# A change to a kernel

A Trainium2 kernel in raw Bass. Each change is traced through the code before it is run; then its result is given, and at the end why.

## The inputs

The reference program's inputs, by name, type and shape:

~~~text
L0_attn_x: float32 [2, 512, 512]
L0_attn_Wq: float32 [512, 512]
L0_attn_Wk: float32 [512, 128]
L0_attn_Wv: float32 [512, 128]
L0_attn_Wo: float32 [512, 512]
L0_ffn_w1q: float32 [1376, 128]
L0_ffn_a1: float32 [2, 512]
L0_ffn_b1: float32 [1376, 2]
L0_ffn_w3q: float32 [1376, 128]
L0_ffn_a3: float32 [2, 512]
L0_ffn_b3: float32 [1376, 2]
L0_ffn_w2q: float32 [512, 344]
L0_ffn_a2: float32 [2, 1376]
L0_ffn_b2: float32 [512, 2]
L1_attn_wq: float32 [512, 4096]
L1_attn_wk: float32 [512, 1024]
L1_attn_wv: float32 [512, 1024]
L1_attn_wo: float32 [4096, 512]
L1_ffn_w_gate_up: float32 [2752, 512]
L1_ffn_w_down: float32 [512, 1376]
~~~

## The kernel

This version passes the check below. Parts that the changes do not touch are left out, as marked.

~~~python
from contextlib import ExitStack
import concourse.bass as bass
from concourse import mybir
F32 = mybir.dt.float32
F32R = mybir.dt.float32r
BF16 = mybir.dt.bfloat16
ALU = mybir.AluOpType
ACT = mybir.ActivationFunctionType
AX_X = mybir.AxisListType.X
P = 128
B, T, D = 2, 512, 512
KT = D // P
NT = B * T // P
QT = T // P
NG, HPG = 8, 4
HD0, HD1 = 16, 128
FF = 1376
# ... lines 18 to 24 left out
J_ALL = 10
class LayerNorm:
    RING = 3
    INVERSES = 5
    def __init__(self, nc, m, ctx, name, banks, folded=False, fresh=False, stats=False, first=0, count=NT, ring=RING,
                 row=None, turns=None, wrap=NT, to=None, parted=None):
        sb = lambda n, shape: ctx.enter_context(nc.sbuf_tensor(f"{name}_{n}", shape, F32))
        sem = lambda n: m.once(nc.alloc_semaphore(f"{name}_{n}"))
# ... lines 33 to 48 left out
        self.turned, self.hi_done, self.lo_done = sem("turned"), sem("hi_done"), sem("lo_done")
# ... lines 50 to 96 left out
    def rows(self, dve, t):
# ... lines 98 to 102 left out
        made = nc.vector.tensor_scalar(self.row[:, t % self.ring, :], m.x[:, x, :], self.mv[:, x, 0:1],
                                       self.rstd[:, x:x + 1], ALU.subtract, ALU.mult)
        if self.folded:
            made.then_inc(self.row_made, 1)
            dve.wait_ge(self.row_made, t + 1)
            made = nc.vector.tensor_reduce(self.quarter[:, t % self.ring, :],
                                           self.row[:, t % self.ring, :].rearrange("p (k n) -> p n k", k=KT), AX_X, ALU.add)
        made.then_inc(self.row_ready, 1)
    def low(self, dve, t):
        nc, m = self.nc, self.m
        dve.wait_ge(self.hi_done, t + 1)
        nc.vector.tensor_tensor(self.h_lo[:, :, self.tokens(t)],
                                self.bank[t % len(self.bank)][:, :].rearrange("p (k n) -> p k n", k=KT),
                                self.h_hi[:, :, self.tokens(t)].bitcast(F32), ALU.subtract).then_inc(self.lo_done, 1)
        if self.folded:
            dve.wait_ge(self.f_hi_done, t + 1)
            nc.vector.tensor_tensor(m.f_lo[:, self.tokens(t)], self.fbank[t % self.ring][:, 0:P],
                                    m.f_hi[:, self.tokens(t)].bitcast(F32), ALU.subtract).then_inc(self.lo_done, 1)
# ... lines 121 to 123 left out
    def high(self, act, t):
        nc, m = self.nc, self.m
        act.wait_ge(self.turned, t + 1)
        nc.scalar.activation(self.h_hi[:, :, self.tokens(t)],
                             self.bank[t % len(self.bank)][:, :].rearrange("p (k n) -> p k n", k=KT), ACT.Copy).then_inc(self.hi_done, 1)
        if self.folded:
            nc.scalar.activation(m.f_hi[:, self.tokens(t)], self.fbank[t % self.ring][:, 0:P],
                                 ACT.Copy).then_inc(self.f_hi_done, 1)
# ... lines 132 to 149 left out
def load_attention_piece(sp, m, inp, g, k):
# ... lines 151 to 156 left out
    src = inp[name].rearrange("(k p) n -> p k n", p=P)[:, :, col * P:(col + 1) * P]
# ... lines 158 to 164 left out
def load_feed_forward_piece(sp, m, inp, s, p):
    at, w = FF_TILES[s % len(FF_TILES)]
    if p == 2:
        src = inp["L1_down_t"][at:at + w, :]
    else:
        src = inp["L1_gate_up_t"].rearrange("(k p) n -> p k n", p=P)[:, :, FF * p + at:FF * p + at + w]
# ... lines 171 to 174 left out
def attention1(nc, m, inp, fresh, ahead):
# ... lines 176 to 185 left out
    LAST = 2 * NG - 1
    with ExitStack() as ctx:
        sb = lambda n, shape, dt=F32: ctx.enter_context(nc.sbuf_tensor(f"a1_{n}", shape, dt))
        ps = lambda n: ctx.enter_context(nc.psum_tensor(f"a1_{n}", [P, 512], F32))
        sem = lambda n: ctx.enter_context(nc.semaphore(f"a1_{n}"))
# ... lines 191 to 194 left out
        rot_a, rot_b = sb("rot_a", [P, 2, T]), sb("rot_b", [P, 2, T])
# ... lines 196 to 206 left out
        tables, stats_made = sem("tables"), sem("stats_made")
        scored, turned, pt_used, x_made, v_turned, outed = (sem(n) for n in (
            "scored", "turned", "pt_used", "x_made", "v_turned", "outed"))
        maxed, inverted, normed, ring_read, c_ready, rotated, v_ready, added = (
            sem(n) for n in ("maxed", "inverted", "normed", "ring_read", "c_ready", "rotated", "v_ready", "added"))
        exped, pt_hi_done, c_hi_done, v_read, p_hi_done, v_hi_done, w_hi_done, wo_hi_done = (sem(n) for n in (
            "exped", "pt_hi_done", "c_hi_done", "v_read", "p_hi_done", "v_hi_done", "w_hi_done", "wo_hi_done"))
        summed, p_ready, w_ready, wo_ready = (sem(n) for n in ("summed", "p_ready", "w_ready", "wo_ready"))
# ... lines 215 to 429 left out
        def _(dve):
# ... lines 431 to 439 left out
            def normalise(u, i, pair):
                dve.wait_ge(exped, 16 * u + 4 * i + 2 * (pair + 1))
                heads = slice(2 * pair, 2 * pair + 2)
# ... lines 443 to 448 left out
            def low(u, i, j):
                n = J_ALL * u + J_CUM[i] + j
                dve.wait_ge(pt_hi_done, n + 1)
                nc.vector.tensor_tensor(pt_lo[:, n % NPT, :], ring[n % 2][:, :],
                                        pt_hi[:, n % NPT, :].bitcast(F32), ALU.subtract).then_inc(ring_read, 1)
# ... lines 454 to 560 left out
        def _(act):
# ... lines 562 to 575 left out
            def high(u, i, j):
                n = J_ALL * u + J_CUM[i] + j
                act.wait_ge(turned, n + 1)
                if n >= NPT:
                    act.wait_ge(pt_used, n - NPT + 1)
                nc.scalar.activation(pt_hi[:, n % NPT, :], ring[n % 2][:, :], ACT.Copy).then_inc(pt_hi_done, 1)
# ... lines 582 to 605 left out
            def out_weights_high(g, h):
                slot, landed, count = piece(g, NC + h)
                act.wait_ge(landed, count)
                if g >= 1:
                    act.wait_ge(outed, (QT + HPG - 1) * (2 * g - 1) + QT + h)
                nc.scalar.activation(wo_hi[:, h, :], m.raw[:, slot, :], ACT.Copy).then_inc(wo_hi_done, 1)
# ... lines 612 to 621 left out
            for u in range(-1, 2 * NG):
                now, more = u >= 0, u + 1 < 2 * NG
                g, fresh_out = u // 2, now and u % 2 == 0
                late, early = u % 2 and 1 <= u < LAST, u % 2 == 0 and u + 2 < 2 * NG
# ... lines 626 to 704 left out
        def _(pool):
            def part_sum(u, c):
                pool.wait_ge(rotated, 5 * u + c + 1)
                nc.gpsimd.tensor_tensor(rot_a[:, c % 2, :], rot_a[:, c % 2, :], rot_b[:, c % 2, :],
                                        ALU.add).then_inc(summed, 1)
# ... lines 710 to 713 left out
            def weights_low(g, c):
                pool.wait_ge(w_hi_done, NC * g + c + 1)
                nc.gpsimd.tensor_tensor(w_lo[:, c, :, :], m.raw[:, piece(g, c)[0], :].rearrange("p (k n) -> p k n", k=KT),
                                        w_hi[:, c, :, :].bitcast(F32), ALU.subtract).then_inc(w_ready, 1)
# ... lines 718 to 723 left out
            for u in range(-1, 2 * NG):
                g, more = u // 2, u + 1 < 2 * NG
                late, early = u % 2 and 1 <= u < LAST, u % 2 == 0 and u + 2 < 2 * NG
# ... lines 727 to 730 left out
                if late:
# ... lines 732 to 753 left out
                    weights_low(g + 1, 4)
def twice(x):
    n = x.shape[1] // HD0
# ... lines 757 to 770 stand in the diff
def key_low(nc, m, t, rotated):
    at = NG * HPG * HD0
    return nc.gpsimd.tensor_tensor(m.k2[t][:, :, 2, :], rotated[:, at:at + NG * HD0].rearrange("p (g n) -> p g n", n=HD0),
                                   m.k2[t][:, :, 0, :].bitcast(F32), ALU.subtract)
def project0(nc, m, inp, fresh):
# ... lines 776 to 782 stand in the diff
        sb = lambda n, shape, dt=F32: ctx.enter_context(nc.sbuf_tensor(f"p0_{n}", shape, dt))
        ps = lambda n: ctx.enter_context(nc.psum_tensor(f"p0_{n}", [P, 512], F32))
        sem = lambda n: m.once(nc.alloc_semaphore(f"p0_{n}"))
# ... lines 786 to 799 stand in the diff
        def _(sp):
            def load_x(first, count):
                sp.dma_start(m.x[:, first:first + count, :], m.x_in[:, first:first + count, :]).then_inc(m.x_loaded[first], 16)
            def load_w(k):
                sp.dma_start(raw_w[:, k, :], w_v[:, k, :]).then_inc(loaded[k], 16)
            load_x(0, 1)
            load_x(1, 1)
            sp.dma_start(m.ident[:, :], inp["c_ident"]).then_inc(m.fetched, 16)
            for k in range(KT - 1):
                load_w(k)
            load_x(2, 2)
# ... lines 811 to 818 stand in the diff
            sp.dma_start(m.mask_t[:, :], inp["c_mask_t"]).then_inc(m.masks, 16)
        @block.tensor
        def _(pe):
# ... lines 822 to 828 left out
            halves = ((qbank, slice(0, QW)), (kvbank, slice(QW, W)))
            ln.turn(pe, 0)
            ln.turn(pe, 1)
            for k in range(KT - 1):
                pe.wait_ge(w_hi_done, k + 1)
# ... lines 834 to 838 left out
            for k in range(KT - 1):
                pe.wait_ge(w_ready, k + 1)
# ... lines 841 to 844 left out
            pe.wait_ge(w_hi_done, KT)
# ... lines 846 to 849 left out
            pe.wait_ge(w_ready, KT)
            for t in range(2):
                for bank, cols in halves:
                    low_pass(t, bank, cols, KT - 1).then_inc(made, 1)
            for t in range(2, NT):
                ln.wait(pe, t + 1)
                for bank, cols in halves:
                    if bank is kvbank:
                        pe.wait_ge(v_ready, t - 1)
                    elif t >= 3:
                        pe.wait_ge(q_rotated, t - 2)
# ... lines 861 to 863 left out
                    last.then_inc(made, 1)
                if t + 2 < NT:
                    ln.turn(pe, t + 2)
# ... lines 867 to 876 stand in the diff
                nc.scalar.activation(w_hi[:, k, :], raw_w[:, k, :], ACT.Copy).then_inc(w_hi_done, 1)
            ln.roots(act, 0)
# ... lines 879 to 886 left out
            ln.high(act, 3)
            for t in range(NT):
# ... lines 889 to 909 stand in the diff
                nc.vector.memset(m.vw[:, t, :, 1, 0:3:2, HD0 + 1:2 * HD0 + 1].bitcast(F32), 0.0)
                nc.vector.memset(m.q2[t][:, :, 3, :].bitcast(F32), 0.0)
# ... lines 912 to 914 left out
            ln.rows(dve, 0)
            ln.rows(dve, 1)
            fill(1)
            ln.low(dve, 0)
            fill(2)
            ln.low(dve, 1)
            for t in range(3, NT):
                fill(t)
            ln.variances(dve, 1)
            ln.inverses(dve, 1)
            ln.rows(dve, 2)
# ... lines 926 to 947 stand in the diff
                if t < 2:
                    ln.variances(dve, t + 2)
                    ln.inverses(dve, t + 2)
                    if t == 0:
                        ln.rows(dve, 4)
                if t == 1:
# ... lines 954 to 963 stand in the diff
                nc.gpsimd.memset(m.k2[t][:, :, 3, :].bitcast(F32), 1.0)
                nc.gpsimd.memset(m.vw[:, t, :, :, 1, :].bitcast(F32), 0.0)
            for t in range(QT):
                fill(t)
            for k in range(KT):
                pool.wait_ge(w_hi_done, k + 1)
                nc.gpsimd.tensor_tensor(w_lo[:, k, :], raw_w[:, k, :], w_hi[:, k, :].bitcast(F32),
# ... lines 971 to 982 stand in the diff
    PAIRS = NG // 2
    X2 = 2
    S_BANKS = [1, 2, 4, 4]
    M_ALL = X2 * J_ALL
    NS = 3
# ... lines 988 to 996 stand in the diff
    def live(u):
        return 0 <= u < NU
    done = m.hand_over()
    with ExitStack() as ctx:
        sb = lambda n, shape, dt=F32: ctx.enter_context(nc.sbuf_tensor(f"a0_{n}", shape, dt))
        ps = lambda n: ctx.enter_context(nc.psum_tensor(f"a0_{n}", [P, 512], F32))
        sem = lambda n: m.once(nc.alloc_semaphore(f"a0_{n}"))
# ... lines 1004 to 1010 left out
        head_sum = sb("head_sum", [P, HPG, X2, HD0])
        head = m.head
        raw_wo = head[:, QT:NT, :, :].rearrange("p t h n -> p t (h n)")
        c_hi, c_lo = sb("c_hi", [P, 2, KT, P], F32R), sb("c_lo", [P, 2, KT, P], F32R)
        score = [ps(f"score{k}") for k in range(NS)]
# ... lines 1016 to 1023 stand in the diff
            "a_loaded", "b_loaded", "b_hi_done", "b_ready"))
        m.w_loaded = [nc.alloc_semaphore(f"f0_w_loaded{n}") for n in range(2)]
        m.w_hi_done, m.w_ready = nc.alloc_semaphore("f0_w_hi_done"), nc.alloc_semaphore("f0_w_ready")
        stats_made = sem("stats_made")
        scored_by, turned_at = {}, {}
        keys_turned, q_turned, qm_turned, scored, t_scored, weighed, backed, c_turned, projected = (sem(n) for n in (
            "keys_turned", "q_turned", "qm_turned", "scored", "t_scored", "weighed", "backed", "c_turned", "projected"))
        keys_read, qm_read, score_read, parted, c_read, divided, head_ready, c_ready = (sem(n) for n in (
            "keys_read", "qm_read", "score_read", "parted", "c_read", "divided", "head_ready", "c_ready"))
        q_read, exped, p_hi_done, p_ready, wo_hi_done, wo_ready, c_hi_done = (sem(n) for n in (
            "q_read", "exped", "p_hi_done", "p_ready", "wo_hi_done", "wo_ready", "c_hi_done"))
        nc.clear_and_free_semaphores(done)
# ... lines 1036 to 1045 stand in the diff
            sp.wait_ge(qm_turned, QT * NU)
            for n in range(2):
                load_gate_up_part(sp, m, inp, n, m.w_loaded[n])
        @block.tensor
        def _(pe):
# ... lines 1051 to 1063 left out
            def turn_keys(u):
                if not live(u):
                    return
# ... lines 1067 to 1074 stand in the diff
                    last = nc.tensor.transpose(bank[:, r * P:(r + 1) * P], x.rearrange("p g s n -> p (g s n)"), m.ident[:, :])
                last.then_inc(keys_turned, 1)
            def turn_queries(u, i, again):
                if not live(u):
                    return
                b, p, n = u // PAIRS, u % PAIRS, QT * u + i
# ... lines 1081 to 1085 left out
                for r in range(HPG):
                    at = X2 * (HPG * p + r)
                    x = m.q2[b * QT + i][:, at:at + X2, :, :].bitcast(F32)
# ... lines 1089 to 1114 left out
            def turned_scores(u, i, x, j):
                if not live(u):
                    return
                mm = weight_at(u, i, x, j)
                if x == 0 and j == 0:
                    pe.wait_ge(qm_read, QT * u + i + 1)
                if mm >= 2:
                    pe.wait_ge(exped, mm - 1)
# ... lines 1123 to 1129 left out
            def weigh(u, i, x, j):
                if not live(u):
                    return
                mm, first, last = weight_at(u, i, x, j), x == 0 and j == 0, x == 1 and j == i
                pe.wait_ge(p_ready, mm + 1)
# ... lines 1135 to 1151 left out
            def turn_tile(t):
                pe.wait_ge(head_ready, QT * (PAIRS * (t // QT + 1) - 1) + t % QT + 1)
                claim_qkbank(c_ready, t + 1)
                for k in range(KT):
                    heads = slice(k * P // HD0, (k + 1) * P // HD0)
# ... lines 1157 to 1284 left out
        def _(dve):
# ... lines 1286 to 1304 left out
            def read_keys(u):
# ... lines 1306 to 1308 left out
                if u >= 2:
                    dve.wait_ge(t_scored, M_ALL * (u - 1))
# ... lines 1311 to 1330 left out
            def take_heads(u, i):
# ... lines 1332 to 1340 left out
                nc.vector.tensor_tensor(s, view[:, :, :, 0:HD0], s, ALU.add).then_inc(divided, 1)
                dve.wait_ge(divided, 3 * n + 3)
                if u == PAIRS and i == 0:
                    dve.wait_ge(wo_ready, KT)
                to = head[:, t, at:at + X2 * HPG, :].rearrange("p (x h) n -> p h x n", x=X2)
                nc.vector.tensor_tensor(to, s, r.unsqueeze(3).to_broadcast([P, HPG, X2, HD0]), ALU.mult).then_inc(head_ready, 1)
            def low(t):
                dve.wait_ge(c_hi_done, t + 1)
                nc.vector.tensor_tensor(c_lo[:, t % 2, :, :], qkbank[:, :].rearrange("p (k n) -> p k n", k=KT),
                                        c_hi[:, t % 2, :, :].bitcast(F32), ALU.subtract).then_inc(c_ready, 1)
            def add_tile(t):
                nc.vector.tensor_tensor(m.x[:, t, :], next_score()[:, :], m.x[:, t, :], ALU.add).then_inc(score_read, 1)
                dve.wait_ge(score_read, count["score"])
                nc.vector.bn_stats(m.stats[:, t, :], m.x[:, t, :]).then_inc(stats_made, 1)
            def make_row(t):
                if t:
                    dve.wait_ge(scored, turned_at[t - 1][1])
                nc.vector.tensor_scalar(next_ln.row[:, 0, :], m.x[:, t, :], next_ln.mv[:, t, 0:1], next_ln.rstd[:, t:t + 1],
                                        ALU.subtract, ALU.mult).then_inc(next_ln.row_ready, 1)
            def low_row(t):
                dve.wait_ge(next_ln.hi_done, t + 1)
                tok = next_ln.tokens(t)
                nc.vector.tensor_tensor(m.h_lo[:, :, tok], next_score()[:, :].rearrange("p (k n) -> p k n", k=KT),
                                        m.h_hi[:, :, tok].bitcast(F32), ALU.subtract).then_inc(score_read, 1)
            def low_rank_low():
# ... lines 1366 to 1376 stand in the diff
                maxima(u, 1, 0, 1)
                maxima(u, 1, 1, 0)
                maxima(u, 1, 1, 1)
# ... lines 1380 to 1387 stand in the diff
                    low(first)
                maxima(u, 2, 0, 2)
                maxima(u, 2, 0, 3)
                if tail:
                    low(QT)
                take_heads(u - 1, 2)
                if tail:
# ... lines 1395 to 1397 left out
                    low(QT + 1)
                    add_tile(QT + 1)
                    low_row(3)
# ... lines 1401 to 1408 stand in the diff
                if first is not None:
                    add_tile(first)
                if u == NU - 1:
# ... lines 1412 to 1415 left out
                if first is not None:
                    low(first + 1)
# ... lines 1418 to 1426 left out
                if tail:
                    add_tile(QT + 2)
                    low(QT + 3)
# ... lines 1430 to 1451 left out
        def _(act):
            def read_queries(u, i):
# ... lines 1454 to 1459 left out
                nc.scalar.activation(q_rows[:, :, :], qkbank[:, :].rearrange("p (h n) -> p h n", h=HPG),
                                     ACT.Copy).then_inc(q_read, 1)
            def exponentials(u, i, x, j):
                if not live(u):
                    return
                mm = weight_at(u, i, x, j)
                act.wait_ge(t_scored, mm + 1)
                if mm >= NE:
                    act.wait_ge(p_ready, mm - NE + 1)
                nc.scalar.activation(prob[:, mm % NE, :], turned[mm % 2][:, :], ACT.Exp).then_inc(exped, 1)
            def high(u, i, x, j):
                if not live(u):
                    return
                mm = weight_at(u, i, x, j)
                act.wait_ge(exped, mm + 1)
                if mm >= NP:
                    act.wait_ge(weighed, mm - NP + 1)
                nc.scalar.activation(p_hi[:, mm % NP, :], prob[:, mm % NE, :], ACT.Copy).then_inc(p_hi_done, 1)
            def high_row(t):
# ... lines 1479 to 1481 left out
                nc.scalar.activation(m.h_hi[:, :, tok], out[:, :].rearrange("p (k n) -> p k n", k=KT),
                                     ACT.Copy).then_inc(next_ln.hi_done, 1)
            def gate_up_high(n):
                act.wait_ge(m.w_loaded[n], 16)
                nc.scalar.activation(gate_up_part(m.w_both[:, 0, :, :], n), gate_up_raw(m, n), ACT.Copy).then_inc(m.w_hi_done, 1)
            def low_rank_high():
                act.wait_ge(m.b_loaded, 16 * 4)
                nc.scalar.activation(m.b_st[:, :], b_raw, ACT.Copy).then_inc(m.b_hi_done, 1)
# ... lines 1490 to 1501 stand in the diff
                    act.wait_ge(projected, t - 1)
                nc.scalar.activation(c_hi[:, t % 2, :, :], qkbank[:, :].rearrange("p (k n) -> p k n", k=KT),
                                     ACT.Copy).then_inc(c_hi_done, 1)
            for u in range(-1, NU + 1):
                first = 2 * (u - PAIRS - 1) if u in (PAIRS + 1, PAIRS + 2) else None
                ahead = 2 * (u - PAIRS) if u in (PAIRS, PAIRS + 1) else None
# ... lines 1508 to 1512 left out
                    low_rank_high()
                    tile_high(QT + 3)
# ... lines 1515 to 1522 stand in the diff
                high(u, 0, 1, 0)
                if first is not None:
# ... lines 1525 to 1536 left out
                read_queries(u + 1, 0)
                high(u, 2, 0, 0)
                if u == NU - 1:
# ... lines 1540 to 1553 stand in the diff
                exponentials(u, 3, 0, 0)
                high(u, 2, 1, 2)
                read_queries(u + 1, 1)
# ... lines 1557 to 1582 left out
        def _(pool):
            def put_maxima(u, i):
# ... lines 1585 to 1587 left out
                heads = m.q2[t][:, at:at + X2 * HPG, 3, :]
                both = nmax[:, i % 2, :, :].rearrange("p h x -> p (h x)")
                pool.wait_ge(score_read, scored_by[n])
                nc.gpsimd.tensor_copy(heads[:, :, 0], both).then_inc(parted, 1)
                pool.wait_ge(parted, 2 * n + 1)
                nc.gpsimd.tensor_tensor(heads[:, :, 1], both, heads[:, :, 0].bitcast(F32), ALU.subtract).then_inc(parted, 1)
# ... lines 1594 to 1605 left out
            for mm in range(M_ALL * NU):
                u, k = mm // M_ALL, mm % M_ALL
# ... lines 1608 to 1614 left out
                    put_maxima(u + 1, 1)
                pool.wait_ge(p_hi_done, mm + 1)
                if mm >= NP:
# ... lines 1618 to 1629 stand in the diff
                    nc.gpsimd.tensor_tensor(wo_lo[:, k, :], raw_wo[:, k, :], wo_hi[:, k, :].bitcast(F32),
                                            ALU.subtract).then_inc(wo_ready, 1)
            for n in range(2):
                pool.wait_ge(m.w_hi_done, n + 1)
                nc.gpsimd.tensor_tensor(gate_up_part(m.w_both[:, 1, :, :], n), gate_up_raw(m, n),
                                        gate_up_part(m.w_both[:, 0, :, :], n).bitcast(F32), ALU.subtract).then_inc(m.w_ready, 1)
# ... lines 1636 to 1639 left out
def load_gate_up_part(sp, m, inp, n, loaded):
    src = inp["L0_w13_t"].rearrange("p (s n) -> p s n", s=2)
    sp.dma_start(gate_up_raw(m, n), gate_up_part(src, n)).then_inc(loaded, 16)
def feed_forward0(nc, m, inp, ahead):
# ... lines 1644 to 1651 left out
    with ExitStack() as ctx:
        sb = lambda n, shape, dt=F32: ctx.enter_context(nc.sbuf_tensor(f"f0_{n}", shape, dt))
        ps = lambda n: ctx.enter_context(nc.psum_tensor(f"f0_{n}", [P, 512], F32))
        sem = lambda n: m.once(nc.alloc_semaphore(f"f0_{n}"))
# ... lines 1656 to 1673 left out
        cleared, a_hi_done, a_ready, loaded_a2, loaded_d = (sem(n) for n in (
            "cleared", "a_hi_done", "a_ready", "loaded_a2", "loaded_d"))
        w_loaded = m.w_loaded + [sem(f"w_loaded{n}") for n in range(EARLY, PARTS)]
        a2_hi_done, a2_ready, d_hi_done, d_ready = (sem(n) for n in ("a2_hi_done", "a2_ready", "d_hi_done", "d_ready"))
        f_made, f_hi_done, f_ready = sem("f_made"), sem("f_hi_done"), sem("f_ready")
        t_made, t_hi_done, t_read, gated, upped, silued, prodded = (sem(n) for n in (
            "t_made", "t_hi_done", "t_read", "gated", "upped", "silued", "prodded"))
        p_hi_done, p_ready, summed, z_hi_done, z_ready, s_made, s_hi_done, s_read, downed, added, stats_made = (sem(n) for n in (
# ... lines 1682 to 1692 left out
        def _(sp):
            for n in range(EARLY, PARTS):
                load_gate_up_part(sp, m, inp, n, w_loaded[n])
            sp.dma_start(a2_raw[:, :, :], inp["L0_a2"]).then_inc(loaded_a2, 16)
            sp.dma_start(d_raw[:, :, :], inp["L0_w2_t"].rearrange("(r p) n -> p r n", p=P)).then_inc(loaded_d, 16)
            if ahead:
                sp.wait_ge(m.w_ready, PARTS)
# ... lines 1700 to 1702 left out
        def _(act):
            def weights_high(n):
                act.wait_ge(w_loaded[n], 16)
                nc.scalar.activation(gate_up_part(w_hi, n), gate_up_raw(m, n), ACT.Copy).then_inc(m.w_hi_done, 1)
            def f_high(b):
                act.wait_ge(f_made, b + 1)
                nc.scalar.activation(m.f_hi[:, b * T:(b + 1) * T], fold(b)[:, :], ACT.Copy).then_inc(f_hi_done, 1)
            def s_high(b):
                act.wait_ge(s_made, NM * (b + 1))
                nc.scalar.activation(s_st[:, b, :], tbank[:, :], ACT.Copy, scale=0.5).then_inc(s_hi_done, 1)
# ... lines 1713 to 1718 left out
            def product_high(k):
# ... lines 1720 to 1722 left out
                nc.scalar.activation(p_hi[:, k % NPS, :], prod[:, k % NPR, :], ACT.Copy).then_inc(p_hi_done, 1)
            def z_high(b, r):
                act.wait_ge(summed, 3 * (NR * b + r) + 3)
                if b:
                    act.wait_ge(downed, 1)
                nc.scalar.activation(z_hi[:, r, :], quarters[:, (NR * b + r) % 2, :], ACT.Copy).then_inc(z_hi_done, 1)
            act.wait_ge(cleared, 1)
            nc.scalar.activation(all_groups(a_st[:, :, :], 2 * R), repeated(m.a_raw[:, :, :]), ACT.Copy).then_inc(a_hi_done, 1)
            ln.roots(act)
            f_high(0)
            for b in range(B):
                for n in range(NM):
                    silu(b, n)
                    if b == 0 and n == 0:
                        act.wait_ge(loaded_a2, 16)
                        act.wait_ge(cleared, 2)
                        nc.scalar.activation(all_groups(a2_st[:, :, :], R), repeated(a2_raw[:, :, :]),
                                             ACT.Copy).then_inc(a2_hi_done, 1)
# ... lines 1741 to 2016 left out
def feed_forward1(nc, m, inp, fresh, x_out):
# ... lines 2018 to 2020 left out
    with ExitStack() as ctx:
        sb = lambda n, shape, dt=F32: ctx.enter_context(nc.sbuf_tensor(f"f1_{n}", shape, dt))
        ps = lambda n: ctx.enter_context(nc.psum_tensor(f"f1_{n}", [P, 512], F32))
        sem = lambda n: ctx.enter_context(nc.semaphore(f"f1_{n}"))
# ... lines 2025 to 2032 left out
        w_hi_done, w_ready, gated, upped, silued, prodded, z_hi_done, z_ready, downed = (sem(n) for n in (
# ... lines 2034 to 2105 left out
        def _(act):
            def weights_high(s, p):
                n = 3 * s + p
                act.wait_ge(m.loaded[n % NRAW], 16 * (m.loads_before[n % NRAW] + n // NRAW + 1))
# ... lines 2110 to 2114 left out
                nc.scalar.activation(piece(w_hi, s, p), piece(raw, s, p), ACT.Copy).then_inc(w_hi_done, 1)
# ... lines 2116 to 2125 left out
            for s in range(ALL):
# ... lines 2127 to 2139 left out
                nc.scalar.activation(z_hi[0:w, s % 2, :], prod[0:w, s % 2, :], ACT.Copy).then_inc(z_hi_done, 1)
        @block.vector
        def _(dve):
            def add_out(b):
                for t in range(QT):
                    dve.wait_ge(finished, QT * b + t + 1)
                    xt = m.x[:, QT * b + t, :]
                    nc.vector.tensor_tensor(xt, out[t][:, :], xt, ALU.add).then_inc(added, 1)
            ln.parts(dve)
            for s in range(ALL):
# ... lines 2150 to 2154 left out
                nc.vector.tensor_tensor(prod[0:w, s % 2, :], act_g[0:w, s % 2, :], ubank[s % 2][0:w, :],
                                        ALU.mult).then_inc(prodded, 1)
# ... lines 2157 to 2163 left out
        def _(pool):
            for s in range(ALL):
                for p in range(3):
                    pool.wait_ge(w_hi_done, 3 * s + p + 1)
                    nc.gpsimd.tensor_tensor(piece(w_lo, s, p), piece(raw, s, p), piece(w_hi, s, p).bitcast(F32),
                                            ALU.subtract).then_inc(w_ready, 1)
def program(nc, inp, out, phases=("attn0", "ffn0", "attn1", "ffn1")):
    with ExitStack() as ctx:
        sb = lambda n, shape, dt=F32: ctx.enter_context(nc.sbuf_tensor(n, shape, dt))
        sem = lambda n: ctx.enter_context(nc.semaphore(n))
# ... lines 2174 to 2179 left out
        pairs = [sem(f"x_loaded{k}") for k in range(NT // 2 + 1)]
        m.x_loaded = pairs[0:2] + [pairs[t // 2 + 1] for t in range(2, NT)]
        m.fetched, m.masks, m.stored = sem("fetched"), sem("masks"), sem("stored")
# ... lines 2183 to 2185 left out
        m.h_hi, m.h_lo = sb("h_hi", [P, KT, NT * P], F32R), sb("h_lo", [P, KT, NT * P], F32R)
        m.raw = sb("raw", [P, NRAW, 512])
        m.loaded, m.loads_before = [sem(f"loaded{k}") for k in range(NRAW)], [0] * NRAW
        first_half = ExitStack()
        fsb = lambda n, shape, dt=F32: first_half.enter_context(nc.sbuf_tensor(n, shape, dt))
        m.f_hi, m.f_lo = fsb("f_hi", [P, NT * P], F32R), fsb("f_lo", [P, NT * P], F32R)
# ... lines 2192 to 2195 left out
        def stage(name):
            scope = ExitStack()
            return scope, lambda n, shape, dt=F32: scope.enter_context(nc.sbuf_tensor(n, shape, dt)), name == phases[0]
        def pieces(x, width):
            return [x[:, at:at + width] for at in range(0, x.shape[1], width)]
        QW, KW = NG * HPG * 4 * HD0, NG * 4 * HD0
        query_rows = pieces(m.h_hi[:, :, :].rearrange("p k n -> p (k n)"), QW)
        query_rows += pieces(m.h_lo[:, :, :].rearrange("p k n -> p (k n)"), QW)
        query_rows += pieces(m.w_both[:, :, :, :].rearrange("p x s n -> p (x s n)"), QW)
        query_rows += [m.raw[:, 0:4, :].rearrange("p k n -> p (k n)").bitcast(F32R)]
        key_rows = pieces(m.f_hi[:, :], KW) + pieces(m.f_lo[:, :], KW) + pieces(m.b_st[:, :], KW)
        if "attn0" in phases:
            scope, ssb, fresh = stage("attn0")
            with scope:
                m.q2 = [rows.rearrange("p (h s n) -> p h s n", s=4, n=HD0) for rows in query_rows]
                m.k2 = [rows.rearrange("p (g s n) -> p g s n", s=4, n=HD0) for rows in key_rows]
                m.vw = ssb("vw", [P, NT, NG // 2, 2, 3, 2 * HD0 + 1], F32R)
# ... lines 2213 to 2224 stand in the diff
                    project0(nc, m, inp, fresh)
                attend0(nc, m, inp)
        if "ffn0" in phases:
            scope, ssb, fresh = stage("ffn0")
            with scope:
                feed_forward0(nc, m, inp, "attn1" in phases)
        first_half.close()
        if "attn1" in phases:
            scope, ssb, fresh = stage("attn1")
            with scope:
                m.rope1 = ssb("rope1", [P, 4, T])
                m.rope1_in = inp["c_rope1"]
                attention1(nc, m, inp, fresh, "ffn1" in phases)
        if "ffn1" in phases:
            scope, ssb, fresh = stage("ffn1")
            with scope:
                feed_forward1(nc, m, inp, fresh, x_out)
# ... lines 2242 to 2327 left out
~~~

## The check

Each version is built for the chip and then run in the instruction-level simulator with its race detector on. The run must end, and the outputs must be finite and agree with the reference within bounds. A version can fail by a data race, a semaphore race, a deadlock, NaN or inf, wrong values, a read of memory that it has not written, or a refusal by the build. The simulator fills memory that was never written with NaN and refuses most reads of bytes that still belong to an earlier tile. The race detector takes semaphore waits and drains, with what follows from them, as order. Queue order serves between TensorE's matmuls and transposes, except in the row-tile case below; on another engine it does not order a compute instruction's write after an earlier compute instruction's read, whatever the distance. It also counts as data races, when nothing orders them, two engines on one PSUM bank and 32-partition quadrant, reads included; two matmuls from different row tiles of one tiling mode into one bank and quadrant; and two Pool instructions in which different Q7 cores both read or both write the same 16 partitions, the cores being counted from each operand's start partition. A wait on an engine's compute instruction covers its earlier compute instructions. Most reads of SBUF or PSUM bytes last written under another tensor's name are refused, padding included.

## Change 1, to the kernel above

~~~diff
--- before.py
+++ after.py
@@ -757,14 +757,13 @@
     return x.rearrange("p (h n) -> p h n", n=HD0).unsqueeze(2).to_broadcast([P, n, 2, HD0])
 def rotate_part(nc, m, t, row, rot_a, rot_b):
     half, heads = HD0 // 2, row.shape[1] // HD0
-    table = lambda x, n: x[:, t % x.shape[1], :].unsqueeze(1).to_broadcast([P, n, half])
-    cos, sin, nsin = m.late_tables if t == NT - 1 else (m.cos0, m.sin0, m.nsin0)
+    table = lambda x, n: x[:, t % QT, :].unsqueeze(1).to_broadcast([P, n, half])
     nc.vector.tensor_tensor(rot_a.rearrange("p (h n) -> p h n", n=half), row.rearrange("p (h n) -> p h n", n=half),
-                            table(cos, 2 * heads), ALU.mult)
+                            table(m.cos0, 2 * heads), ALU.mult)
     src = row.rearrange("p (h s n) -> p h s n", s=2, n=half)
     dst = rot_b.rearrange("p (h s n) -> p h s n", s=2, n=half)
-    nc.vector.tensor_tensor(dst[:, :, 0, :], src[:, :, 1, :], table(nsin, heads), ALU.mult)
-    return nc.vector.tensor_tensor(dst[:, :, 1, :], src[:, :, 0, :], table(sin, heads), ALU.mult)
+    nc.vector.tensor_tensor(dst[:, :, 0, :], src[:, :, 1, :], table(m.nsin0, heads), ALU.mult)
+    return nc.vector.tensor_tensor(dst[:, :, 1, :], src[:, :, 0, :], table(m.sin0, heads), ALU.mult)
 def query_low(nc, m, t, rotated):
     return nc.vector.scalar_tensor_tensor(m.q2[t][:, :, 1, :], rotated[:, 0:NG * HPG * HD0].rearrange("p (h n) -> p h n", n=HD0),
                                           float(HD0) ** -0.5, m.q2[t][:, :, 0, :].bitcast(F32), ALU.mult, ALU.subtract)
@@ -776,7 +775,6 @@
     NQ, NKV = NG * HPG, NG
     QW, KW = NQ * HD0, NKV * HD0
     W = QW + 2 * KW
-    LATE = NT - 1
     PARTS = [range(t, t + 2) for t in range(0, NT, 2)]
     w_v = inp["L0_qkv"].rearrange("(k p) n -> p k n", p=P)
     with ExitStack() as ctx:
@@ -786,14 +784,14 @@
         raw_w = sb("raw_w", [P, KT, W])
         w_hi, w_lo = sb("w_hi", [P, KT, W], F32R), sb("w_lo", [P, KT, W], F32R)
         rot_a = sb("rot_a", [P, 2, QW + KW])
-        rot_b = [m.late_a, m.late_b]
+        rot_b = m.rot_b
         ln_rows = m.head[:, 0:QT, :, :].rearrange("p t h n -> p (t h n)")[:, 0:LayerNorm.RING * D]
         qbank, kvbank = [ps(f"qbank{k}") for k in range(3)], [ps(f"kvbank{k}") for k in range(2)]
         ln = LayerNorm(nc, m, ctx, "n0", [ps(f"turned{k}") for k in range(LayerNorm.RING)], fresh=fresh, wrap=QT, to=(m.h0_hi, m.h0_lo),
                        parted=PARTS, row=ln_rows.rearrange("p (r d) -> p r d", d=D))
         loaded, tables = [sem(f"loaded{k}") for k in range(KT)], sem("tables")
-        w_hi_done, w_ready, v_read, v_ready, made, q_rotated, rotated, summed, hi_done, q_ready, k_ready = (sem(n) for n in (
-            "w_hi_done", "w_ready", "v_read", "v_ready", "made", "q_rotated", "rotated", "summed", "hi_done", "q_ready", "k_ready"))
+        w_hi_done, w_ready, v_read, v_ready, made, q_rotated, k_rotated, summed, hi_done, q_ready, k_ready = (sem(n) for n in (
+            "w_hi_done", "w_ready", "v_read", "v_ready", "made", "q_rotated", "k_rotated", "summed", "hi_done", "q_ready", "k_ready"))
         cast = sem("cast")
         block = ctx.enter_context(nc.Block())
         @block.sync
@@ -811,8 +809,6 @@
             load_w(KT - 1)
             for to, of in ((m.cos0, "c_cos0"), (m.sin0, "c_sin0"), (m.nsin0, "c_nsin0")):
                 sp.dma_start(to[:, :, :], inp[of]).then_inc(tables, 16)
-            for to, of in zip(m.late_tables, ("c_cos0", "c_sin0", "c_nsin0")):
-                sp.dma_start(to[:, :, :], inp[of][:, QT - 1:QT, :]).then_inc(tables, 16)
             load_x(4, 2)
             load_x(6, 2)
             sp.dma_start(m.mask[:, :], inp["c_mask"]).then_inc(m.masks, 16)
@@ -867,10 +863,11 @@
         @block.scalar
         def _(act):
             def high(t):
-                act.wait_ge(summed, t + 1)
                 r = rot_a[:, t % 2, :]
+                act.wait_ge(summed, 2 * t + 1)
                 nc.scalar.activation(m.q2[t][:, :, 0:4:2, :], twice(r[:, 0:QW]), ACT.Copy,
                                      scale=float(HD0) ** -0.5).then_inc(hi_done, 1)
+                act.wait_ge(summed, 2 * t + 2)
                 nc.scalar.activation(m.k2[t][:, :, 0:2, :], twice(r[:, QW:QW + KW]), ACT.Copy).then_inc(hi_done, 1)
             def weights_high(k):
                 act.wait_ge(loaded[k], 16)
@@ -889,21 +886,18 @@
                 if t >= 1:
                     high(t - 1)
                 act.wait_ge(made, 2 * t + 2)
-                kv = kvbank[t % 2]
-                if t == LATE:
-                    nc.scalar.activation(m.late_row[:, 0:QW], qbank[t % 3][:, :], ACT.Copy)
-                    nc.scalar.activation(m.late_row[:, QW:QW + KW], kv[:, 0:KW], ACT.Copy)
-                v = kv[:, KW:2 * KW].rearrange("p (g x n) -> p g x n", x=2, n=HD0)
+                v = kvbank[t % 2][:, KW:2 * KW].rearrange("p (g x n) -> p g x n", x=2, n=HD0)
                 nc.scalar.activation(m.vw[:, t, :, 0, 0:3:2, 0:HD0], v, ACT.Copy)
                 nc.scalar.activation(m.vw[:, t, :, 1, 0:3:2, 0:HD0], v, ACT.Copy).then_inc(v_read, 1)
                 if t < 2:
                     ln.roots(act, t + 2)
                 elif t + 2 < NT:
                     ln.high(act, t + 2)
+            high(NT - 1)
         @block.vector
         def _(dve):
             def low(t):
-                dve.wait_ge(hi_done, 2 * t + 2)
+                dve.wait_ge(hi_done, 2 * t + 1)
                 query_low(nc, m, t, rot_a[:, t % 2, :]).then_inc(q_ready, 1)
             def fill(t):
                 nc.vector.memset(m.vw[:, t, :, :, 0:3:2, HD0].bitcast(F32), 1.0)
@@ -926,22 +920,20 @@
             ln.rows(dve, 3)
             ln.low(dve, 2)
             ln.low(dve, 3)
-            dve.wait_ge(tables, 16 * 6)
+            dve.wait_ge(tables, 16 * 3)
             for t in range(NT):
-                if t < LATE:
-                    dve.wait_ge(made, 2 * t + 1)
-                    if t >= 2:
-                        dve.wait_ge(k_ready, t - 1)
-                        dve.wait_ge(q_ready, t - 1)
-                    rotate_part(nc, m, t, qbank[t % 3][:, :], rot_a[:, t % 2, 0:QW], rot_b[t % 2][:, 0:QW]).then_inc(q_rotated, 1)
+                dve.wait_ge(made, 2 * t + 1)
+                if t >= 2:
+                    dve.wait_ge(k_ready, t - 1)
+                    dve.wait_ge(q_ready, t - 1)
+                rotate_part(nc, m, t, qbank[t % 3][:, :], rot_a[:, t % 2, 0:QW], rot_b[t % 2][:, 0:QW]).then_inc(q_rotated, 1)
                 if t >= 2:
                     low(t - 1)
                 if t >= 2 and t + 3 < NT:
                     ln.rows(dve, t + 3)
                 dve.wait_ge(v_read, t + 1)
-                if t < LATE:
-                    rotate_part(nc, m, t, kvbank[t % 2][:, 0:KW], rot_a[:, t % 2, QW:QW + KW],
-                                rot_b[t % 2][:, QW:QW + KW]).then_inc(rotated, 1)
+                rotate_part(nc, m, t, kvbank[t % 2][:, 0:KW], rot_a[:, t % 2, QW:QW + KW],
+                            rot_b[t % 2][:, QW:QW + KW]).then_inc(k_rotated, 1)
                 nc.vector.tensor_tensor(m.vw[:, t, :, 0, 0:3:2, HD0 + 1:2 * HD0 + 1],
                                         kvbank[t % 2][:, KW:2 * KW].rearrange("p (g x n) -> p g x n", x=2, n=HD0),
                                         m.vw[:, t, :, 0, 0:3:2, 0:HD0].bitcast(F32), ALU.subtract).then_inc(v_ready, 1)
@@ -954,10 +946,11 @@
                     low(0)
                 elif 2 <= t and t + 2 < NT:
                     ln.low(dve, t + 2)
-                if t == LATE - 1:
+                if t == NT - 2:
                     dve.wait_ge(m.masks, 16 * 2)
                     for to, of in ((m.ident_r, m.ident), (m.ident_b, m.ident), (m.mask_b, m.mask), (m.mask_t_b, m.mask_t)):
                         nc.vector.tensor_copy(to[:, :], of[:, :]).then_inc(cast, 1)
+            low(NT - 1)
         @block.gpsimd
         def _(pool):
             def fill(t):
@@ -971,12 +964,14 @@
                                         ALU.subtract).then_inc(w_ready, 1)
             for t in range(QT, NT):
                 fill(t)
-            for t in range(LATE):
-                pool.wait_ge(rotated, t + 1)
-                nc.gpsimd.tensor_tensor(rot_a[:, t % 2, :], rot_a[:, t % 2, :], rot_b[t % 2],
-                                        ALU.add).then_inc(summed, 1)
+            for t in range(NT):
+                a, b = rot_a[:, t % 2, :], rot_b[t % 2]
+                pool.wait_ge(q_rotated, t + 1)
+                nc.gpsimd.tensor_tensor(a[:, 0:QW], a[:, 0:QW], b[:, 0:QW], ALU.add).then_inc(summed, 1)
+                pool.wait_ge(k_rotated, t + 1)
+                nc.gpsimd.tensor_tensor(a[:, QW:QW + KW], a[:, QW:QW + KW], b[:, QW:QW + KW], ALU.add).then_inc(summed, 1)
                 pool.wait_ge(hi_done, 2 * t + 2)
-                key_low(nc, m, t, rot_a[:, t % 2, :]).then_inc(k_ready, 1)
+                key_low(nc, m, t, a).then_inc(k_ready, 1)
 def attend0(nc, m, inp):
     wo_v = inp["L0_attn_Wo"].rearrange("(k p) n -> p k n", p=P)
     NU = B * NG // 2
@@ -988,9 +983,7 @@
     NE, NP, NQ = 3, 4, 2
     V1 = HD0 + 1
     VW = HD0 + V1
-    QW, KW = NG * HPG * HD0, NG * HD0
-    LATE_SUM, LATE_LOW = M_ALL + 2, M_ALL + 10
-    WO_LOW = [2 * M_ALL + 4, 2 * M_ALL + 13, 3 * M_ALL + 4, 3 * M_ALL + 13]
+    WO_LOW = [M_ALL + 4, 2 * M_ALL + 4, 3 * M_ALL + 2, 3 * M_ALL + 5]
     VX = X2 * VW
     def weight_at(u, i, x, j):
         return M_ALL * u + i * (i + 1) + X2 * j + x
@@ -1016,8 +1009,6 @@
         turned = [ps("turned0"), ps("turned1")]
         qkbank, hbank, cbank = ps("qkbank"), ps("hbank"), ps("cbank")
         loaded, zeroed = sem("loaded"), sem("zeroed")
-        late_rotated, late_summed, late_hi_done, late_ready = (sem(n) for n in (
-            "late_rotated", "late_summed", "late_hi_done", "late_ready"))
         next_ln = LayerNorm(nc, m, ctx, "n1a", None, count=QT, ring=1, turns=[None])
         b_raw = head[:, 0:QT, :, :].rearrange("p t h n -> p (t h n)")
         m.a_loaded, m.b_loaded, m.b_hi_done, m.b_ready = (nc.alloc_semaphore(f"f0_{n}") for n in (
@@ -1036,10 +1027,9 @@
         block = ctx.enter_context(nc.Block())
         @block.sync
         def _(sp):
+            sp.dma_start(raw_wo, wo_v).then_inc(loaded, 16)
             sp.dma_start(m.a_raw[:, :, :], inp["L0_a13"]).then_inc(m.a_loaded, 16)
             sp.dma_start(m.pick[:, :], inp["c_pick"]).then_inc(m.a_loaded, 16)
-            sp.wait_ge(late_ready, 2)
-            sp.dma_start(raw_wo, wo_v).then_inc(loaded, 16)
             sp.wait_ge(c_turned, QT)
             for g in range(4):
                 sp.dma_start(b_raw[32 * g:32 * (g + 1), :], inp["L0_b13e"]).then_inc(m.b_loaded, 16)
@@ -1067,8 +1057,6 @@
                 bank = qkbank if u else hbank
                 if u:
                     claim_qkbank(keys_read, 2 * (u + 1))
-                if u == PAIRS:
-                    pe.wait_ge(late_ready, 2)
                 b, p = u // PAIRS, u % PAIRS
                 for r in range(QT):
                     x = m.k2[b * QT + r][:, X2 * p:X2 * (p + 1), :, :].bitcast(F32)
@@ -1366,11 +1354,6 @@
                 dve.wait_ge(m.b_hi_done, 1)
                 at = m.b_st[64:96, :]
                 nc.vector.tensor_tensor(at, b_raw[64:96, :], at.bitcast(F32), ALU.subtract).then_inc(m.b_ready, 1)
-            def late_rotate():
-                rotate_part(nc, m, NT - 1, m.late_row, m.late_a, m.late_b).then_inc(late_rotated, 1)
-            def late_low():
-                dve.wait_ge(late_hi_done, 1)
-                query_low(nc, m, NT - 1, m.late_a).then_inc(late_ready, 1)
             for u in range(-1, NU + 1):
                 first = 2 * (u - PAIRS - 1) if u in (PAIRS + 1, PAIRS + 2) else None
                 tail = u == NU
@@ -1380,8 +1363,6 @@
                 if u == NU - 1:
                     dve.wait_ge(stats_made, QT)
                     next_ln.variances(dve)
-                if u == 1:
-                    late_rotate()
                 maxima(u, 2, 0, 0)
                 maxima(u, 2, 0, 1)
                 if first is not None:
@@ -1401,8 +1382,6 @@
                     low(QT + 2)
                 read_queries(u, 1)
                 maxima(u, 2, 1, 0)
-                if u == 2:
-                    late_low()
                 maxima(u, 2, 1, 1)
                 maxima(u, 2, 1, 2)
                 maxima(u, 2, 1, 3)
@@ -1490,12 +1469,6 @@
             def out_weights_high(k):
                 act.wait_ge(loaded, 16)
                 nc.scalar.activation(wo_hi[:, k, :], raw_wo[:, k, :], ACT.Copy).then_inc(wo_hi_done, 1)
-            def late_high():
-                act.wait_ge(late_summed, 1)
-                r = m.late_a
-                nc.scalar.activation(m.q2[NT - 1][:, :, 0:4:2, :], twice(r[:, 0:QW]), ACT.Copy,
-                                     scale=float(HD0) ** -0.5).then_inc(late_hi_done, 1)
-                nc.scalar.activation(m.k2[NT - 1][:, :, 0:2, :], twice(r[:, QW:QW + KW]), ACT.Copy).then_inc(late_hi_done, 1)
             def tile_high(t):
                 act.wait_ge(c_turned, t + 1)
                 if t >= 2:
@@ -1515,8 +1488,10 @@
                 exponentials(u, 0, 0, 0)
                 read_queries(u, 3)
                 high(u, 0, 0, 0)
-                if 2 <= u < PAIRS:
-                    out_weights_high(2 * u - 4)
+                if 1 <= u < PAIRS:
+                    out_weights_high(u - 1)
+                if u == PAIRS - 1:
+                    out_weights_high(KT - 1)
                 if u == NU - 1:
                     next_ln.roots(act)
                 exponentials(u, 0, 1, 0)
@@ -1540,14 +1515,10 @@
                     high_row(1)
                 exponentials(u, 2, 1, 0)
                 high(u, 2, 1, 0)
-                if u == 1:
-                    late_high()
                 exponentials(u, 2, 0, 1)
                 exponentials(u, 2, 1, 1)
                 high(u, 2, 0, 1)
                 high(u, 2, 1, 1)
-                if 2 <= u < PAIRS:
-                    out_weights_high(2 * u - 3)
                 exponentials(u, 2, 0, 2)
                 exponentials(u, 2, 1, 2)
                 high(u, 2, 0, 2)
@@ -1618,12 +1589,6 @@
                     pool.wait_ge(weighed, mm - NP + 1)
                 nc.gpsimd.tensor_tensor(p_lo[:, mm % NP, :], prob[:, mm % NE, :], p_hi[:, mm % NP, :].bitcast(F32),
                                         ALU.subtract).then_inc(p_ready, 1)
-                if mm == LATE_SUM:
-                    pool.wait_ge(late_rotated, 1)
-                    nc.gpsimd.tensor_tensor(m.late_a, m.late_a, m.late_b, ALU.add).then_inc(late_summed, 1)
-                if mm == LATE_LOW:
-                    pool.wait_ge(late_hi_done, 2)
-                    key_low(nc, m, NT - 1, m.late_a).then_inc(late_ready, 1)
                 if mm in WO_LOW:
                     k = WO_LOW.index(mm)
                     pool.wait_ge(wo_hi_done, k + 1)
@@ -2213,12 +2178,10 @@
                 m.head = ssb("head", [P, NT, NG * HPG, HD0])
                 late = m.head[:, QT:NT, :, :].rearrange("p t h n -> p (t h n)")
                 rows = (NG * HPG + NG) * HD0
-                m.late_row, m.late_a, m.late_b = (late[:, k * rows:(k + 1) * rows] for k in range(3))
+                m.rot_b = [late[:, k * rows:(k + 1) * rows] for k in range(2)]
                 tables, width = m.mask_w[:, P:T - P], QT * HD0 // 2
                 m.cos0, m.sin0, m.nsin0 = (tables[:, k * width:(k + 1) * width].rearrange("p (t n) -> p t n", t=QT)
                                            for k in range(3))
-                half = HD0 // 2
-                m.late_tables = [late[:, 3 * rows + k * half:3 * rows + (k + 1) * half].unsqueeze(1) for k in range(3)]
                 with ExitStack() as inner:
                     isb = lambda n, shape, dt=F32: inner.enter_context(nc.sbuf_tensor(n, shape, dt))
                     m.h0_hi, m.h0_lo = isb("h0_hi", [P, KT, QT * P], F32R), isb("h0_lo", [P, KT, QT * P], F32R)
~~~

### Trace

1. The diff in order.
 - `rotate_part`: late tables dropped; every tile indexes `cos0/sin0/nsin0` at `t % QT`.
 - `project0` set-up: `LATE` gone; `rot_b = m.rot_b`; semaphore `rotated` becomes `k_rotated`.
 - sync: three late table DMAs removed.
 - scalar: `high(t)` waits `summed` 2t+1, then 2t+2; late copies of `qbank`/`kvbank` removed; `high(NT - 1)` added.
 - vector: `low` waits `hi_done` 2t+1; `tables` waited at 48; rotations run for all eight tiles; `low(NT - 1)` added.
 - gpsimd: two adds per tile, each with a `summed` increment; eight trips.
 - `attend0`: `WO_LOW` becomes [24, 44, 62, 65]; late semaphores, helpers and waits removed; `raw_wo` DMA goes first and unwaited; `out_weights_high` is placed at u = 1, 2, 3, 3.
 - `program`: `m.rot_b` is two 640-column slices of `head[:, QT:NT]`.

2. Shapes. QW = 32·16 = 512 and KW = 128, so a row is 640 columns. The late half of `head` has 4·512 = 2048 columns and `rot_b` takes 1280. `ln_rows` takes 1536 columns of the other half. The tables take 96 of the 256 columns of `mask_w[:, P:T-P]`, with shape [P, 4, 8]; `t % QT` stays in 0..3. No overlap and nothing out of bounds.

3. Tables. Three DMAs add 16 each to `tables`, and `dve.wait_ge(tables, 16 * 3)` needs all 48. An early pass through a partial total is impossible, because 48 is the full sum.

4. Does the cast at t = 6 overwrite tables that tile 7 now reads? The definitions of `mask_b` and the others are left out. In the passing version the k-half rotation of tile 6 reads table row 2 on VectorE and the cast follows on VectorE with only a `masks` wait between them. Queue order there does not order a write after an earlier read, so an overlap with those bytes would already have been a race. The tables are one packed 96-column piece and the cast targets are full 128-column tiles, so sharing only row 3 is implausible. The order 6 to 7 adds no visible hazard.

5. `summed` arithmetic. GpSimd at t = 0 makes it 1 (q) and 2 (k); t = 3 gives 7 and 8; t = 7 gives 15 and 16. ScalarE waits 2t+1 before reading `r[:, 0:QW]` and 2t+2 before `r[:, QW:QW + KW]`: 1/2, 7/8, 15/16. Each read follows the add it needs.

6. `hi_done` arithmetic. `high(t)` posts 2t+1 after the q copy and 2t+2 after the k copy. `low(t)` reads only `q2[t]` slot 0 and the q columns, so 2t+1 suffices; the q add is ordered through the copy's own wait. GpSimd waits 2t+2 before `key_low`, which reads `k2` slot 0 and the k columns. That wait also closes GpSimd's read of its own add, since the k copy followed `summed` 2t+2. The Trainium skill's GPSIMD page warns that consecutive Pool instructions are no barrier across cores; here the two adds touch disjoint columns and each core keeps to its partitions.

7. Reuse of `rot_a` and `rot_b`. At t = 2 VectorE waits `k_ready` 1 and `q_ready` 1: `key_low(0)` and `low(0)`. `k_ready` 1 follows `hi_done` 2, hence both ScalarE reads of tile 0 and both GpSimd adds, which read `rot_b[0]`. At t = 7 both waits are 6, covering tile 5, the last user of slot 1 before it. `low(5)` was issued at t = 6, so the wait on VectorE's own count can be met. The k half is written later in the same trip and is covered by the same waits.

8. PSUM. TensorE writes `qbank[t % 3]` after `q_rotated` t-2, tile t-3 being the bank's last user: t = 7 needs 5. It writes `kvbank[t % 2]` after `v_ready` t-1, which follows the k rotation and the subtract of tile t-2, and VectorE had waited `v_read` before touching that bank. Removing the ScalarE copies leaves VectorE as the only reader of `qbank`. Each bank has one user at a time.

9. Can the `project0` loop stall? At its trip t ScalarE runs `high(t-1)`, needing q and k rotations of t-1. The k rotation needs `v_read` t, posted in ScalarE's trip t-1. At t, VectorE's `low(t-1)` needs `hi_done` 2t-1, obtainable from the q sum alone. At the end, `high(7)` needs `summed` 16, from rotations that precede `low(7)` on VectorE; `low(7)` needs 15; `key_low(7)` needs 16. All increments exist ahead of their waits.

10. Bytes of tile 7. `q2[7]` is `m.raw[:, 0:4, :]` and `k2[7]` a piece of `b_st`; both were already partly filled in `project0` by `fill(7)`. The values written in slots 0, 1 and 2 are those the late path made. The removed `late_ready` wait in `turn_keys` guarded writes that no longer happen in `attend0`.

11. The `raw_wo` DMA. Does it overwrite `rot_b` while GpSimd still reads it in tiles 6 and 7? The wait on `late_ready` is gone, and the two regions share `head[:, QT:NT]`. The earlier block closes with `project0`'s ExitStack, and `m.hand_over()` comes before the new block; its body is left out. The passing code already relies on that boundary: `attend0`'s new SBUF and PSUM tensors reuse released space, and `turn_keys(0)` shows no `project0` semaphore for `k2` in its printed lines. The boundary therefore has to order engines, and this DMA sits behind it. Later writes to these bytes, by `take_heads` at u = PAIRS, wait `wo_ready` KT.

12. Output weights. ScalarE issues k = 0 at u = 1, k = 1 at u = 2, and k = 2 and 3 at u = 3, each after `high(u, 0, 0, 0)`. GpSimd waits `wo_hi_done` 1 at mm = 24 (u = 1, index 4), 2 at 44, 3 at 62 and 4 at 65. At each of these it has already waited `p_hi_done` mm+1, for a high issued after the weight copy in the printed order: indices 4, 4, 2 and 5, with tile i = 0 holding 0 and 1. The waits can therefore be met. `wo_ready` reaches 4 at mm = 65, before `take_heads` for u = 4 needs it. All four indices are in `WO_LOW`, so every k is split once.

13. Leftovers. No printed line still uses `LATE`, `late_a`, `late_tables`, `rotated` of `project0` or `attend0`'s `QW`. Semaphores fall in number and no SBUF is added. Operands are legal: one PSUM input per VectorE operation, SBUF only on GpSimd.

14. Weighing. Counts, reuse and progress all close. The riskiest new access is the unwaited `sp.dma_start(raw_wo, wo_v)` over `rot_b`; the block's end closes it. The forecast is a pass, with a data race there as the main residue.

Verdict before the run: it passes the check (chance of passing: 82 in 100).

### Result

The version passed the check.

## Why change 1 passed

A near version deadlocked:

~~~text
DeadlockException: Deadlock detected!
simulate(): machine quiescent with 53 timeline(s) still parked — deadlock:
  core 0 I-163: parked on SemWait { wait: SyncWait { sync_type: semaphore, id: 128, ant_name: Some("p0_v_ready"), wait_mode: sem_ge_imm, wait_value: Some(1), wait_reg: None }, receive_overhead_ns: 29 }
  core 0 I-360: parked on SemWait { wait: SyncWait { sync_type: semaphore, id: 114, ant_name: Some("n0_chain"), wait_mode: sem_ge_imm, wait_value: Some(19), wait_reg: None }, receive_overhead_ns: 8 }
~~~

From that version to this one:

~~~diff
--- before.py
+++ after.py
@@ -921,5 +921,5 @@
             ln.low(dve, 2)
             ln.low(dve, 3)
-            dve.wait_ge(tables, 16 * 6)
+            dve.wait_ge(tables, 16 * 3)
             for t in range(NT):
                 dve.wait_ge(made, 2 * t + 1)
~~~

The easiest place to break is the count on `tables`. Before the change six DMAs fed it: three for `cos0`, `sin0`, `nsin0` and three for `m.late_tables`, each adding 16, so `16 * 6` = 96 could be met. The change deletes the loop over `m.late_tables`. Three DMAs remain and the sum stops at 48, which `dve.wait_ge(tables, 16 * 3)` asks for exactly.

The near version kept `16 * 6`. VectorE would then stop before its loop `for t in range(NT):` and never post `v_ready`. The message fits: I-163 is parked on `p0_v_ready` at 1, which matches `pe.wait_ge(v_ready, t - 1)` at t = 2. I-360 is parked on `n0_chain` at 19. Its code is left out; it is likely a LayerNorm step fed by `ln.variances` or `ln.inverses` inside that same loop. The VectorE wait is not among the two printed of 53, but the only differing line is the `tables` wait.

The deciding rule comes from the code's increments and the message: a wait for a value above every increment that can arrive never ends. The Trainium skill's hang page lists unsatisfiable semaphore waits as a cause. The near version on a chip was not run.

The trace in hindsight. The forecast was right. Step 3 decided it: three increments of 16 make 48, the value waited for. Step 4 rested on left-out definitions of `mask_b` and its companions and called an overlap "implausible"; the pass settles that doubt for the simulator. Step 11 rested on the boundary between the blocks to order the unwaited `raw_wo` DMA after the last reads of `rot_b`; the pass shows no race there, without showing which line provides the order. Step 10 places `q2[7]` and `k2[7]` although the shapes of `m.w_both` and `m.b_st` are left out.

To carry over. When a change removes DMAs that increment a shared semaphore, recount the increments that remain and compare the total with every wait on that semaphore.
